# A change to a kernel

A Trainium2 kernel in Tile for eight cores. Each change is traced through the code before it is run; then its result is given, and at the end why.

## The inputs

From the reference program:

~~~python
kernel_name = 'mk_adaln_d1_jaxref_r8_43ea11'
~~~

The reference program's inputs, by name, type and shape, before any split over the cores:

~~~text
L0_attn_x: bfloat16 [4, 512, 256]
L0_attn_wq: bfloat16 [256, 256]
L0_attn_wk: bfloat16 [256, 64]
L0_attn_wv: bfloat16 [256, 64]
L0_attn_wo: bfloat16 [256, 256]
L0_ffn_gate_w: bfloat16 [16, 256]
L0_ffn_expert_up_w: bfloat16 [16, 352, 256]
L0_ffn_expert_down_w: bfloat16 [16, 256, 176]
L0_ffn_shared_up_w: bfloat16 [704, 256]
L0_ffn_shared_down_w: bfloat16 [256, 352]
L0_c: bfloat16 [4, 256]
L0_wmod: bfloat16 [256, 1536]
~~~

## The kernel

This version passes the check below.

~~~python
import contextlib
import math
import ml_dtypes
import numpy as np
import concourse.bass as bass
from concourse import mybir
from concourse.kernels.custom_comms.operand import get_peer_info
from concourse.libnrt import PhysicalAddress, logical_to_physical_core_id
ACT = mybir.ActivationFunctionType
ALU = mybir.AluOpType
AX = mybir.AxisListType
BF = mybir.dt.bfloat16
F32 = mybir.dt.float32
REPEAT = 2
HALF = (slice(0, 128), slice(128, 256))
GROUPS = [list(range(8))]
def input_shard_spec():
    return {
        "L0_attn_x": (("core_a", "core_b"), None, None),
        "L0_c": (("core_a", "core_b"), None),
    }
def _tables():
    f = np.arange(64)[None, :]
    p = np.arange(128)[:, None]
    masks = np.stack([2 * f + j >= p for j in range(2)]).astype(np.float32)
    ident = np.eye(128, dtype=np.float32)
    ones8 = np.zeros((128, 4, 32), np.float32)
    for i in range(4):
        ones8[:, i, 8 * i : 8 * i + 8] = 1
    key = np.arange(256)[None, :]
    caps = np.stack([np.where(key <= 2 * p + j, 3.3e38, -3.3e38) for j in range(2)]).astype(np.float32)
    b = ml_dtypes.bfloat16
    return masks.astype(b), ident.astype(b), ones8.reshape(128, 128).astype(b), caps.astype(b)
def kernel(tc, ins, outs):
    nc = tc.nc
    out = outs[0]
    x, c = ins["L0_attn_x"], ins["L0_c"]
    wq, wk, wv, wo = (ins["L0_attn_" + n] for n in ("wq", "wk", "wv", "wo"))
    gate_w, eu, ed = ins["L0_ffn_gate_w"], ins["L0_ffn_expert_up_w"], ins["L0_ffn_expert_down_w"]
    su, sd, wmod = ins["L0_ffn_shared_up_w"], ins["L0_ffn_shared_down_w"], ins["L0_wmod"]
    np_mask, np_id, np_ones8, np_cap = _tables()
    d_mask, d_id = nc.inline_tensor(np_mask, name="t_mask"), nc.inline_tensor(np_id, name="t_id")
    d_ones8 = nc.inline_tensor(np_ones8, name="t_ones")
    d_cap = nc.inline_tensor(np_cap, name="t_cap")
    with (
        tc.sbuf_pool(name="w", bufs=1) as w,
        tc.sbuf_pool(name="st", bufs=4) as st,
        tc.sbuf_pool(name="pp", bufs=8) as pp,
        tc.tile_pool(name="dp", bufs=1, space=bass.MemoryType.DRAM) as dp,
        tc.psum_pool(name="ps", bufs=3) as ps,
        tc.psum_pool(name="pm", bufs=2) as pm,
        contextlib.ExitStack() as es,
    ):
        ET = mybir.EngineType
        es.enter_context(tc.manual_schedule(engines={ET.PE, ET.Activation, ET.DVE, ET.Pool, ET.SP}))
        def S():
            return ps.tile([128, 2, 512], F32, name="s")
        def M(dt=F32):
            return pm.tile([128, 512 if dt == F32 else 1024], dt, name="m")
        xa = w.tile([128, 4, 256], BF, name="xa")
        xv = x[0].rearrange("(k p) d -> p k d", p=128)
        cT = w.tile([128, 2], BF, name="cT")
        wm = w.tile([128, 2, 1536], BF, name="wm")
        wmv = wmod[:, :].rearrange("(k p) n -> p k n", p=128)
        ident = w.tile([128, 128], BF, name="ident")
        ones8 = w.tile([128, 4, 32], BF, name="ones8")
        wqs = w.tile([128, 2, 288], BF, name="wqs")
        nc.vector.memzero(wqs[:, :, 256:288])
        wks = w.tile([128, 2, 64], BF, name="wks")
        wkp = w.tile([128, 2, 8, 32], BF, name="wkp")
        wvs = w.tile([128, 2, 64], BF, name="wvs")
        wos = w.tile([128, 2, 256], BF, name="wos")
        wog = w.tile([128, 2, 256], BF, name="wog")
        mask = w.tile([128, 64], BF, name="mask")
        cap = w.tile([128, 256], BF, name="cap")
        xo = w.tile([128, 2, 256], BF, name="xo")
        wdT = w.tile([128, 9, 256], BF, name="wdT")
        cwB = w.tile([128, 2, 22, 128], BF, name="cwB")
        edt = cwB[:].rearrange("p q c n -> p (q c n)")[:, 0:4352].unsqueeze(1)
        gwT = w.tile([128, 2, 16], BF, name="gwT")
        suT = w.tile([128, 2, 704], BF, name="suT")
        euT = w.tile([128, 2, 5632], BF, name="euT")
        edT = w.tile([128, 1, 4096], BF, name="edT")
        nc.sync.dma_start(out=xa[:, 0:2], in_=xv[:, 0:2])
        nc.scalar.dma_start(out=cT[:], in_=c[0].rearrange("(k p) -> p k", p=128))
        nc.gpsimd.dma_start(out=ident[:], in_=d_id[:, :])
        nc.gpsimd.dma_start(out=ones8[:].rearrange("p a b -> p (a b)"), in_=d_ones8[:, :])
        nc.sync.dma_start(out=xa[:, 2:4], in_=xv[:, 2:4])
        nc.scalar.dma_start(out=wm[:, :, 0:512], in_=wmv[:, :, 0:512])
        nc.sync.dma_start(out=wks[:], in_=wk[:, :].rearrange("(k p) n -> p k n", p=128))
        nc.sync.dma_start(out=wqs[:, :, 0:256], in_=wq[:, :].rearrange("(k p) n -> p k n", p=128))
        nc.sync.dma_start(out=wvs[:], in_=wv[:, :].rearrange("(k p) n -> p k n", p=128))
        j = nc.sync.partition_id() % 2
        nc.sync.dma_start(out=mask[:], in_=d_mask[bass.ds(j, 1)].squeeze(0))
        nc.sync.dma_start(out=xo[:], in_=x[0].rearrange("(t p two) d -> two p t d", two=2, p=128)[bass.ds(j, 1)].squeeze(0))
        nc.sync.dma_start(out=wm[:, :, 512:1536], in_=wmv[:, :, 512:1536])
        nc.sync.dma_start(out=wos[:], in_=wo[:, :].rearrange("(k p) n -> p k n", p=128))
        nc.sync.dma_start(out=cap[:], in_=d_cap[bass.ds(j, 1)].squeeze(0))
        nc.sync.dma_start_transpose(out=gwT[:], in_=gate_w[:, :])
        nc.sync.dma_start_transpose(out=suT[:], in_=su[:, :])
        nc.sync.dma_start_transpose(out=euT[:], in_=eu[:, :, :].flatten_outer_dims())
        nc.sync.dma_start_transpose(out=edT[:], in_=ed[:, :, :].flatten_outer_dims()[:, 0:128])
        nc.sync.dma_start_transpose(out=wdT[:, 6:8], in_=sd[:, 0:256])
        nc.sync.dma_start_transpose(out=edt[:, :, 4096:4352], in_=sd[:, 224:352])
        nc.sync.dma_start_transpose(out=edt[:, :, 0:4096], in_=ed[:, :, :].flatten_outer_dims()[:, 48:176])
        nc.sync.dma_start(out=wdT[0:96, 8], in_=edt[32:128, 0, 4096:4352])
        tails = edt[80:128, 0, 0:4096].rearrange("p (h e d) -> p h e d", h=2, e=8)
        packed = wdT[:, 0:6].rearrange("p (h c) d -> p h c d", h=2)
        for e in range(8):
            r0 = e * 48
            while r0 < e * 48 + 48:
                r1 = min(e * 48 + 48, (r0 // 128 + 1) * 128)
                n = r1 - r0
                nc.sync.dma_start(
                    out=packed[r0 % 128 : r0 % 128 + n, :, r0 // 128], in_=tails[r0 - e * 48 : r1 - e * 48, :, e]
                )
                r0 = r1
        warm = w.tile([128, 512], BF, name="warm")
        nc.vector.memzero(warm[:])
        dum = w.tile([128, 2], F32, name="dum")
        nc.scalar.activation(dum[:], warm[:, 0:2], ACT.Exp)
        nc.vector.memzero(wkp[:])
        ebase = w.tile([128, 16], F32, name="ebase")
        mhalf = w.tile([128, 4], F32, name="mhalf")
        onec = w.tile([128, 1], BF, name="onec")
        nc.gpsimd.memset(onec[:], 1.0)
        gs = w.tile([128, 2, 8], F32, name="gs")
        cwb = w.tile([128, 2, 128], BF, name="cwb")
        nc.gpsimd.memset(mhalf[:], -0.5)
        nc.gpsimd.memset(ebase[:], math.e)
        nc.gpsimd.memset(gs[:], -1e30)
        nc.gpsimd.memset(cwb[:], 0.0)
        vpad = w.tile([128, 4, 8, 160], BF, name="vpad")
        nc.vector.memzero(vpad[:, 0:2].rearrange("p k g c -> p (k g c)").bitcast(F32))
        nc.gpsimd.memset(vpad[:, 2:4].rearrange("p k g c -> p (k g c)").bitcast(F32), 0.0)
        pw = M()
        def dummies(n):
            for _ in range(n):
                nc.tensor.matmul(pw[:], lhsT=warm[:, 0:128], rhs=warm[:], start=True, stop=True)
        dummies(11)
        jpe = nc.tensor.partition_id() % 2
        sc = w.tile([128, 2], F32, name="sc")
        nc.scalar.activation(sc[:], cT[:], ACT.Exp, scale=-1.0)
        scb = w.tile([128, 2, 128], BF, name="scb")
        scv = w.tile([128, 2], BF, name="scv")
        def silu_c():
            nc.vector.tensor_scalar_add(sc[:], sc[:], 1.0)
            yield
            nc.vector.reciprocal(sc[:], sc[:])
            yield
            nc.vector.tensor_mul(scv[:], sc[:], cT[:])
            yield
        mods = w.tile([128, 8], F32, name="mods")
        def mod_mm(m0):
            p = M()
            for a in range(2):
                for dc in range(2):
                    for k in range(2):
                        o = (m0 + a) * 256 + dc * 128
                        nc.tensor.matmul(
                            p[:, 2 * a + dc : 2 * a + dc + 1], lhsT=wm[:, k, o : o + 128], rhs=scv[:, k : k + 1],
                            start=(k == 0), stop=(k == 1),
                        )
            return p
        def mod_evac(dst, p):
            nc.vector.tensor_copy(dst[:, 0:2], p[:, 0:2])
            nc.vector.tensor_scalar_add(dst[:, 2:4], p[:, 2:4], 1.0)
        def ln_stats(src, n, more=lambda: None):
            stt = st.tile([128, n, 6], F32, name="lnst")
            agg = st.tile([128, n, 2], F32, name="lnag")
            for b in range(n):
                nc.vector.bn_stats(out=stt[:, b], in_=src[:, b])
            more()
            for b in range(n):
                nc.vector.bn_aggr(out=agg[:, b], in_=stt[:, b])
            more()
            rs = st.tile([128, n], F32, name="lnrs")
            nc.vector.tensor_scalar_add(rs[:], agg[:, :, 1], 1e-5)
            nc.gpsimd.tensor_tensor(rs[:], rs[:], mhalf[:, 0:n], op=ALU.pow)
            return agg, rs
        def ln_norm(dst, src, n, agg, rs):
            for b in range(n):
                nc.vector.tensor_scalar(
                    dst[:, b], src[:, b], agg[:, b, 0:1], rs[:, b : b + 1], op0=ALU.subtract, op1=ALU.mult
                )
        xn = w.tile([128, 4, 256], BF, name="xn")
        hT = w.tile([128, 2, 256, 2], BF, name="hT")
        hflat = hT[:].rearrange("p c f two -> p c (f two)")
        QT = w.tile([128, 2, 2, 4, 128], BF, name="QT")
        KT = w.tile([128, 2, 512], BF, name="KT")
        def h_transpose(hf):
            if hf == 0:
                pt = ps.tile([128, 2, 1024], BF, name="s")
            else:
                pt = M(BF)[:].rearrange("p (c n) -> p c n", c=2)
            for dc in range(2):
                for kb in range(2):
                    nc.tensor.transpose(
                        pt[:, dc, kb * 128 : (kb + 1) * 128],
                        xn[:, 2 * hf + kb, dc * 128 : (dc + 1) * 128], ident[:],
                    )
            return pt
        def h_evac(hf, pt, dc, eng):
            o, i = hflat[:, dc, hf * 256 : (hf + 1) * 256], pt[:, dc, 0:256]
            if eng == "v":
                nc.vector.tensor_scalar(o, i, mods[:, 2 + dc : 3 + dc], mods[:, dc : dc + 1], op0=ALU.mult, op1=ALU.add)
            else:
                nc.scalar.activation(o, i, ACT.Identity, scale=mods[:, 2 + dc : 3 + dc], bias=mods[:, dc : dc + 1])
        def qk_mm(hf, t):
            p = S()
            for k in range(2):
                nc.tensor.matmul(
                    p[0:128, 1, 0:256], lhsT=wkp[:, k, 4 * t : 4 * t + 4].rearrange("p g d -> p (g d)")[:, 0:128],
                    rhs=hflat[:, k, hf * 256 : (hf + 1) * 256], start=(k == 0), stop=(k == 1),
                )
            for i in range(4):
                o = t * 128 + i * 8
                for k in range(2):
                    nc.tensor.matmul(
                        p[0:128, 0, i * 128 : (i + 1) * 128], lhsT=wqs[:, k, o : o + 128],
                        rhs=hT[:, k, hf * 128 : (hf + 1) * 128, bass.ds(jpe, 1)].squeeze(2),
                        start=(k == 0), stop=(k == 1),
                    )
            return p
        def kB_mm():
            p = M()
            for t in range(2):
                for k in range(2):
                    nc.tensor.matmul(
                        p[0:128, t * 256 : (t + 1) * 256],
                        lhsT=wkp[:, k, 4 * t : 4 * t + 4].rearrange("p g d -> p (g d)")[:, 0:128],
                        rhs=hflat[:, k, 256:512], start=(k == 0), stop=(k == 1),
                    )
            return lambda: nc.vector.tensor_copy(KT[0:128, :, 256:512], p[0:128].rearrange("p (t n) -> p t n", t=2))
        def qB_mm(t):
            p = M()
            for i in range(4):
                o = t * 128 + i * 8
                for k in range(2):
                    nc.tensor.matmul(
                        p[0:128, i * 128 : (i + 1) * 128], lhsT=wqs[:, k, o : o + 128],
                        rhs=hT[:, k, 128:256, bass.ds(jpe, 1)].squeeze(2), start=(k == 0), stop=(k == 1),
                    )
            return lambda: nc.vector.tensor_copy(QT[0:128, 1, t].rearrange("p i q -> p (i q)"), p[0:128])
        def k_evac(hf, t, p):
            nc.vector.tensor_copy(KT[0:128, t, hf * 256 : (hf + 1) * 256], p[0:128, 1, 0:256])
        def q_evac(hf, t, p, eng):
            f = nc.vector.tensor_copy if eng == "v" else nc.scalar.copy
            f(QT[0:128, hf, t].rearrange("p i q -> p (i q)"), p[0:128, 0])
        def v_mm(hf):
            pv = M()
            for kb in range(2):
                for k in range(2):
                    nc.tensor.matmul(
                        pv[:, kb * 64 : (kb + 1) * 64],
                        lhsT=hflat[:, k, (2 * hf + kb) * 128 : (2 * hf + kb + 1) * 128], rhs=wvs[:, k],
                        start=(k == 0), stop=(k == 1),
                    )
            return pv
        def v_evac(hf, pv):
            vc = st.tile([128, 16, 8], BF, name="vc")
            nc.vector.tensor_copy(vc[:].rearrange("p a d -> p (a d)"), pv[:, 0:128])
            nc.gpsimd.tensor_copy(
                vpad[:, 2 * hf : 2 * hf + 2].rearrange("p k g (i c) -> p (k g) i c", c=40)[:, :, :, 0:8],
                vc[:].unsqueeze(2).broadcast_to((128, 16, 4, 8)),
            )
        scale = 1.0 / math.sqrt(8)
        yT = w.tile([128, 2, 2, 128], BF, name="yT")
        def scores(hf, t, kb, mid, pre):
            nq = 64 if kb == 2 * hf + 1 else 128
            ss = []
            for rp in range(2):
                s = S()
                ss.append(s)
            for _ in range(REPEAT if nq == 128 else 1):
                for r in range(4):
                    nc.tensor.matmul(
                        ss[r // 2][:, r % 2, 0 : 4 * nq], lhsT=KT[32 * r : 32 * r + 32, t, kb * 128 : (kb + 1) * 128],
                        rhs=QT[32 * r : 32 * r + 32, hf, t, :, 128 - nq : 128], start=True, stop=True,
                    )
            if pre is not None:
                pre()
            res = []
            for rp in range(2):
                P = pp.tile([128, 2, 512], BF, name="P")
                nc.scalar.activation(P[:, :, 0 : 4 * nq], ss[rp][:, :, 0 : 4 * nq], ACT.Exp, scale=scale)
                if kb >= 2 * hf:
                    pd = P[:, :, 0 : 4 * nq].rearrange("p c (h q) -> p c h q", q=nq)[:, :, :, 0:64]
                    nc.vector.tensor_tensor(
                        pd, pd, mask[:].unsqueeze(1).unsqueeze(1).broadcast_to((128, 2, 4, 64)), op=ALU.mult
                    )
                res.append(P)
                if rp == 0 and mid is not None:
                    mid()
            return res
        def pv(hf, t, kb, Ps, nd, first, last):
            nq = 64 if kb == 2 * hf + 1 else 128
            for i in range(4):
                for a in range(2):
                    for r in range(4):
                        lhsT = vpad[:, kb, 4 * t + r, 32 * i : 32 * i + 32] if a == 0 else ones8[:, i]
                        nc.tensor.matmul(
                            nd[32 * r : 32 * r + 32, a * 256 + 128 - nq : a * 256 + 128], lhsT=lhsT,
                            rhs=Ps[r // 2][:, r % 2, i * nq : (i + 1) * nq],
                            start=(first and i == 0 and a == 0), stop=(last and i == 3),
                            tile_position=(0, 32 * r), skip_group_check=True,
                        )
        stray = w.tile([128, 4, 128], BF, name="stray")
        safe = w.tile([1, 2], mybir.dt.int32, name="safe")
        def check_range(hf):
            pk = M()
            for t in range(2):
                nc.tensor.matmul(pk[0:1, 0:128], lhsT=onec[:], rhs=stray[:, 2 * hf + t], start=(t == 0), stop=(t == 1))
            cnt = st.tile([1, 1], F32, name="cnt")
            nc.vector.tensor_reduce(cnt[:], pk[0:1, 0:128], axis=AX.X, op=ALU.add)
            nc.vector.tensor_scalar(safe[:, hf : hf + 1], cnt[:], 0.0, None, op0=ALU.is_equal)
        def load_ok(hf):
            return nc.values_load(
                safe[:, hf : hf + 1], min_val=0, max_val=1,
                skip_runtime_bounds_check_because="a comparison result, 0 or 1",
            )
        yrow = w.tile([128, 2, 128], BF, name="yrow")
        def safe_attention(hf, ok, more=None):
            nk = 256 * (hf + 1)
            with tc.If(ok < 1, preferred_fallthrough_block=True):
                b0 = M()
                b1 = M() if hf else b0
                sc0 = b0[:, 0:nk]
                pt = b1[:, 256 : 256 + nk // 2].bitcast(BF)
                py = b1[:, 240:248] if hf else b0[:, 400:408]
                with tc.For_i(0, 4) as i:
                    qi = st.tile([128, 2, 128], BF, name="f_q")
                    nc.vector.tensor_copy(qi[:], QT[:, hf, :, bass.ds(i, 1)].squeeze(2))
                    for t in range(2):
                        for r in range(4):
                            nc.tensor.matmul(
                                sc0, lhsT=qi[32 * r : 32 * r + 32, t],
                                rhs=KT[32 * r : 32 * r + 32, t, 0:nk], start=True, stop=True,
                            )
                            sm = st.tile([128, 512], F32, name="f_s")
                            nc.vector.tensor_tensor(sm[:, nk - 256 : nk], sc0[:, nk - 256 : nk], cap[:], op=ALU.min)
                            if hf:
                                nc.vector.tensor_copy(sm[:, 0:256], sc0[:, 0:256])
                            mx = st.tile([128, 1], F32, name="f_m")
                            nc.vector.tensor_reduce(mx[:], sm[:, 0:nk], axis=AX.X, op=ALU.max)
                            nc.vector.tensor_scalar(sm[:, 0:nk], sm[:, 0:nk], mx[:], scale, op0=ALU.subtract, op1=ALU.mult)
                            pr = st.tile([128, 512], BF, name="f_p")
                            nc.gpsimd.tensor_tensor(
                                pr[:, 0:nk], ebase[:, 0:1].broadcast_to((128, nk)), sm[:, 0:nk], op=ALU.pow
                            )
                            dn = st.tile([128, 1], F32, name="f_d")
                            nc.vector.tensor_reduce(dn[:], pr[:, 0:nk], axis=AX.X, op=ALU.add)
                            nc.vector.reciprocal(dn[:], dn[:])
                            for kb in range(nk // 128):
                                nc.tensor.transpose(
                                    pt[:, kb * 128 : (kb + 1) * 128], pr[:, kb * 128 : (kb + 1) * 128], ident[:]
                                )
                            pT = st.tile([128, 512], BF, name="f_pt")
                            nc.vector.tensor_copy(pT[:, 0:nk], pt[:, 0:nk])
                            for kb in range(nk // 128):
                                nc.tensor.matmul(
                                    py, lhsT=pT[:, kb * 128 : (kb + 1) * 128], rhs=vpad[:, kb, 4 * t + r, 0:8],
                                    start=(kb == 0), stop=(kb == nk // 128 - 1),
                                )
                            nc.vector.tensor_scalar(
                                yrow[:, t, bass.ds(32 * r + 8 * i, 8)], py, dn[:], None, op0=ALU.mult
                            )
                for t in range(2):
                    nc.tensor.transpose(pt[:, t * 128 : (t + 1) * 128], yrow[:, t], ident[:])
                nc.vector.tensor_copy(yT[:, :, hf], pt[:, 0:256].rearrange("p (t n) -> p t n", t=2))
                if more is not None:
                    more()
        def normalize(hf, t, nd, between=lambda: None):
            rec = st.tile([128, 128], F32, name="rec")
            nc.vector.reciprocal(rec[:], nd[:, 256:384])
            between()
            nc.vector.tensor_mul(yT[:, t, hf], nd[:, 0:128], rec[:])
            clip = st.tile([128, 128], F32, name="clip")
            def in_range():
                eng = nc.vector if (hf, t) == (1, 1) else nc.gpsimd
                eng.tensor_scalar(clip[:], rec[:], 1e20, 1e-25, op0=ALU.min, op1=ALU.max)
                eng.tensor_tensor(stray[:, 2 * hf + t], clip[:], rec[:], op=ALU.subtract)
            state["chk"].append(in_range)
        steps = []
        for hf in range(2):
            for t in range(2):
                kbs = [0, 1] if hf == 0 else [2, 3, 0, 1]
                for n, kb in enumerate(kbs):
                    steps.append((hf, t, kb, n == 0, n == len(kbs) - 1))
        state = {"pend": [], "nd": None, "chk": [], "later": False}
        def range_ops():
            while state["chk"]:
                state["chk"].pop(0)()
        def flush_pv(keep):
            while len(state["pend"]) > keep:
                hf, t, kb, first, last, Ps = state["pend"].pop(0)
                if first:
                    state["nd"] = M()
                pv(hf, t, kb, Ps, state["nd"], first, last)
                if last and state["later"]:
                    state["norm"] = (hf, t, state["nd"])
                elif last:
                    normalize(hf, t, state["nd"])
        def att_step(n, mid=None, pre=None, lag=2):
            hf, t, kb, first, last = steps[n]
            state["pend"].append((hf, t, kb, first, last, scores(hf, t, kb, mid, pre)))
            flush_pv(lag)
        mods2 = w.tile([128, 4], F32, name="mods2")
        grow = w.tile([128, 2, 256], F32, name="grow")
        gtl = w.tile([128, 2, 16, 48], BF, name="gtl")
        utl = w.tile([128, 2, 16, 48], BF, name="utl")
        sel = w.tile([128, 22 * 128], BF, name="sel")
        def prep_mods():
            mod_evac(mods2, mod_mm(3))
        def prep_row(a):
            m = (2, 5)[a]
            pg = M()
            for k in range(2):
                nc.tensor.matmul(
                    pg[:, 0:256], lhsT=scb[:, k], rhs=wm[:, k, m * 256 : (m + 1) * 256], start=(k == 0), stop=(k == 1)
                )
            g = st.tile([128, 256], F32, name="gfl")
            gsg = st.tile([128, 256], F32, name="gsg")
            gab = st.tile([128, 256], F32, name="gab")
            if a:
                nc.scalar.activation(g[:], pg[:, 0:256], ACT.Copy, scale=2.0)
            else:
                nc.vector.tensor_scalar_mul(g[:], pg[:, 0:256], 2.0)
            yield
            nc.vector.tensor_scalar(gsg[:], g[:], 0.0, 0.5, op0=ALU.is_ge, op1=ALU.subtract)
            nc.vector.scalar_tensor_tensor(gab[:], g[:], -1.0, g[:], op0=ALU.mult, op1=ALU.max)
            nc.vector.scalar_tensor_tensor(grow[:, a], gab[:], 0.5, gsg[:], op0=ALU.max, op1=ALU.mult)
        def prep_pool():
            nc.gpsimd.tensor_copy(
                sel[:, 0:2048].rearrange("p (e n) -> p e n", n=128), ident[:, 0:16].unsqueeze(2).broadcast_to((128, 16, 128))
            )
            nc.gpsimd.tensor_copy(
                sel[:, 2048:2816].rearrange("p (e n) -> p e n", n=48), ident[:, 0:16].unsqueeze(2).broadcast_to((128, 16, 48))
            )
        def prep_tails(k):
            euv = euT[:].rearrange("p k (e i) -> p k e i", e=16)
            nc.gpsimd.tensor_copy(gtl[:, k], euv[:, k, :, 128:176])
            nc.gpsimd.tensor_copy(utl[:, k], euv[:, k, :, 304:352])
        def prep_wo():
            nc.gpsimd.tensor_tensor(wog[:], wos[:], grow[:, 0].unsqueeze(1).broadcast_to((128, 2, 256)), op=ALU.mult)
        gtf, utf = gtl[:].rearrange("p k e i -> p k (e i)"), utl[:].rearrange("p k e i -> p k (e i)")
        x2 = w.tile([128, 2, 256], F32, name="x2")
        xn2 = w.tile([128, 2, 256], BF, name="xn2")
        h2T = w.tile([128, 2, 2, 128], BF, name="h2T")
        cwT = w.tile([128, 2, 128], BF, name="cwT")
        cwE = dp.tile([768, 128], BF, name="cwE")
        cwD = [dp.tile([16, 128], BF, name=f"cwD{q}") for q in range(2)]
        def spread_main(q):
            nc.sync.dma_start(out=cwD[q][:], in_=cwT[0:16, q])
            if q == 0:
                nc.sync.dma_start(
                    out=cwE[:].rearrange("(e r) n -> e r n", r=48),
                    in_=cwT[0:16, q].unsqueeze(1).broadcast_to((16, 48, 128)),
                )
            for a in (0, 8):
                nc.sync.dma_start(
                    out=cwB[:, q, a : a + 8].rearrange("p a b -> p (a b)"),
                    in_=cwD[q][a : a + 8].rearrange("a b -> (a b)").unsqueeze(0).broadcast_to((128, 1024)),
                )
            if q == 0:
                nc.sync.dma_start(out=cwB[:, q, 16:22], in_=cwE[:].rearrange("(c p) n -> p c n", p=128))
        def post(q):
            po = M()
            for t in range(2):
                nc.tensor.matmul(po[:, 0:256], lhsT=yT[:, t, q], rhs=wog[:, t], start=(t == 0), stop=(t == 1))
            yield
            nc.vector.tensor_add(x2[:, q], po[:, 0:256], xo[:, q])
            yield
            yield
            stt = st.tile([128, 6], F32, name="lnst2")
            agg = st.tile([128, 2], F32, name="lnag2")
            rs = st.tile([128, 1], F32, name="lnrs2")
            nc.vector.bn_stats(out=stt[:], in_=x2[:, q])
            yield
            nc.vector.bn_aggr(out=agg[:], in_=stt[:])
            yield
            nc.vector.tensor_scalar_add(rs[:], agg[:, 1:2], 1e-5)
            nc.gpsimd.tensor_tensor(rs[:], rs[:], mhalf[:, 0:1], op=ALU.pow)
            yield
            nc.vector.tensor_scalar(xn2[:, q], x2[:, q], agg[:, 0:1], rs[:], op0=ALU.subtract, op1=ALU.mult)
            yield
            pt = M(BF)
            for dc in range(2):
                nc.tensor.transpose(pt[:, dc * 128 : (dc + 1) * 128], xn2[:, q, dc * 128 : (dc + 1) * 128], ident[:])
            yield
            for dc in range(2):
                nc.vector.tensor_scalar(
                    h2T[:, q, dc], pt[:, dc * 128 : (dc + 1) * 128], mods2[:, 2 + dc : 3 + dc], mods2[:, dc : dc + 1],
                    op0=ALU.mult, op1=ALU.add,
                )
            yield
        def gate_a(q):
            pl = M()
            for dc in range(2):
                nc.tensor.matmul(pl[:, 0:16], lhsT=h2T[:, q, dc], rhs=gwT[:, dc], start=(dc == 0), stop=(dc == 1))
            return pl
        def gate_x(q, pl):
            lg = pl[:, 0:16]
            mx = st.tile([128, 1], F32, name="mx")
            nc.vector.tensor_reduce(mx[:], lg, axis=AX.X, op=ALU.max)
            lm = st.tile([128, 16], F32, name="lm")
            nc.vector.tensor_scalar(lm[:], lg, mx[:], None, op0=ALU.subtract)
            ex = st.tile([128, 16], F32, name="ex")
            nc.gpsimd.tensor_tensor(ex[:], ebase[:], lm[:], op=ALU.pow)
            return lm, ex
        def gate_b(q, lm, ex):
            nc.vector.tensor_reduce(gs[:, q, 0:4], lm[:].rearrange("p (g e) -> p g e", g=4), axis=AX.X, op=ALU.max)
            yield
            m8 = st.tile([128, 8], F32, name="m8")
            gr = st.tile([128, 8], F32, name="gr")
            nc.vector.max(m8[:], gs[:, q])
            nc.vector.memset(m8[:, 2:8], 1.0)
            yield
            nc.vector.match_replace(gr[:], m8[:], gs[:, q], 2.0)
            yield
            nc.vector.tensor_scalar(gr[:, 0:4], gr[:, 0:4], 2.0, -1e30, op0=ALU.not_equal, op1=ALU.mult)
            yield
            msk = st.tile([128, 16], F32, name="msk")
            nc.vector.tensor_tensor(
                msk[:].rearrange("p (g e) -> p g e", g=4), gr[:, 0:4].unsqueeze(2).broadcast_to((128, 4, 4)),
                lm[:].rearrange("p (g e) -> p g e", g=4), op=ALU.add,
            )
            yield
            e8 = st.tile([128, 8], F32, name="e8")
            er = st.tile([128, 16], F32, name="er")
            nc.vector.max(e8[:], msk[:])
            nc.vector.memset(e8[:, 4:8], 1.0)
            yield
            nc.vector.match_replace(er[:], e8[:], msk[:], 2.0)
            yield
            sm = st.tile([128, 1], F32, name="sm")
            nc.vector.tensor_reduce(sm[:], ex[:], axis=AX.X, op=ALU.add)
            cw = st.tile([128, 16], F32, name="cw")
            ws = st.tile([128, 1], F32, name="ws")
            nc.vector.scalar_tensor_tensor(
                cw[:], er[:], 2.0, ex[:], op0=ALU.is_equal, op1=ALU.mult, accum_out=ws[:]
            )
            yield
            yield
            nc.vector.scalar_tensor_tensor(ws[:], sm[:], 1e-20, ws[:], op0=ALU.mult, op1=ALU.add)
            yield
            nc.vector.reciprocal(ws[:], ws[:])
            yield
            nc.vector.tensor_scalar(cwb[:, q, 0:16], cw[:], ws[:], None, op0=ALU.mult)
            yield
        def gate_c(q):
            pc = M(BF)
            nc.tensor.transpose(pc[:, 0:128], cwb[:, q], ident[:])
            return lambda: nc.vector.tensor_copy(cwT[:, q], pc[:, 0:128])
        def spread(q, c0, vec=False):
            n = min(8, 22 - c0)
            pb = S()
            for cc in range(n):
                o = (c0 + cc) * 128
                nc.tensor.matmul(
                    pb[:, cc // 4, (cc % 4) * 128 : (cc % 4 + 1) * 128], lhsT=sel[:, o : o + 128], rhs=cwT[:, q],
                    start=True, stop=True,
                )
            (nc.vector.tensor_copy if vec else nc.scalar.copy)(
                cwB[:, q, c0 : c0 + n].rearrange("p a b -> p (a b)"), pb[:].rearrange("p a b -> p (a b)")[:, 0 : n * 128]
            )
        shared = [(suT, cc * 128, suT, 352 + cc * 128, wdT[: 96 if cc == 2 else 128, 6 + cc], None) for cc in range(3)]
        main = [(euT, e * 352, euT, e * 352 + 176, edT[:, 0, e * 256 : (e + 1) * 256], e) for e in range(16)]
        tail = [(gtf, cc * 128, utf, cc * 128, wdT[:, cc], 16 + cc) for cc in range(6)]
        order = [shared[2]] + shared[0:2] + main + tail
        groups = [order[0:1]] + [order[a : a + 4] for a in range(1, 25, 4)]
        mine = w.tile([128, 2, 256], BF, name="mine")
        avs, late = {}, {}
        def up(q, n, via_act=False, at=None, mid=None):
            g = groups[n]
            m = 96 if len(g) == 1 else 128
            gu = S()
            for b, ch in enumerate(g):
                for a in range(2):
                    for k in range(2):
                        src, o = ch[2 * a], ch[2 * a + 1]
                        po = a * 256 + (b % 2) * 128
                        nc.tensor.matmul(
                            gu[0:m, b // 2, po : po + 128], lhsT=src[:, k, o : o + m], rhs=h2T[:, q, k],
                            start=(k == 0), stop=(k == 1),
                        )
                if b == at:
                    mid()
            sg = pp.tile([128, 4, 128], BF, name="sg")
            if (q, n) not in avs:
                avs[q, n] = pp.tile([128, 4, 128], BF, name="av", bufs=14)
            av = avs[q, n]
            nb = len(g)
            hb = (nb + 1) // 2
            wd = min(nb, 2) * 128
            sgv = sg[:].rearrange("p (h b) t -> p h (b t)", h=2)
            avv = av[:].rearrange("p (h b) t -> p h (b t)", h=2)
            nc.scalar.activation(sgv[0:m, 0:hb, 0:wd], gu[0:m, 0:hb, 0:wd], ACT.Silu)
            uv = gu[0:m, 0:hb, 256 : 256 + wd]
            if via_act:
                ub = pp.tile([128, 4, 128], BF, name="ub")
                uv = ub[:].rearrange("p (h b) t -> p h (b t)", h=2)[0:m, 0:hb, 0:wd]
                nc.scalar.copy(uv, gu[0:m, 0:hb, 256 : 256 + wd])
            late[q, n] = lambda: nc.vector.tensor_mul(avv[0:m, 0:hb, 0:wd], sgv[0:m, 0:hb, 0:wd], uv)
        def gated(q, n):
            late[q, n]()
        def weigh(q, n, eng):
            g, av = groups[n], avs[q, n]
            rt = [b for b in range(len(g)) if g[b][5] is not None]
            if rt:
                b0, c0 = rt[0], g[rt[0]][5]
                eng.tensor_tensor(
                    av[:, b0 : len(g)], av[:, b0 : len(g)], cwB[:, q, c0 : c0 + len(rt)], op=ALU.mult
                )
        accs = {}
        def acc(q):
            if q not in accs:
                accs[q] = [M()] * 2 if q == 0 else [S()[:, 0], S()[:, 0]]
            return accs[q]
        def down(q, n, h, stop=False):
            a = acc(q)
            g = groups[n]
            m = 96 if len(g) == 1 else 128
            for b, ch in enumerate(g):
                for cols, t in ((slice(0, 256), a[0]),) if h is None else ((HALF[h], a[h]),):
                    nc.tensor.matmul(
                        t[:, cols], lhsT=avs[q, n][0:m, b], rhs=ch[4][0:m, cols],
                        start=(n == 0 and b == 0), stop=(stop and b == 3),
                    )
        def finish(q, h=None):
            cols = slice(0, 256) if h is None else HALF[h]
            yq = st.tile([128, 256], F32, name="yq")
            nc.vector.tensor_mul(yq[:, cols], accs[q][h or 0][:, cols], grow[:, 1, cols])
            nc.vector.tensor_add(mine[:, q, cols], yq[:, cols], x2[:, q, cols])
        got = [w.tile([128, 8, 256], BF, name=f"got{q}") for q in range(2)]
        def collect(q):
            ov = out[:, :, :].rearrange("b (t p two) d -> t p b two d", two=2, t=2)[q]
            recv = cc.sems[q]
            for arm in tc.SwitchCoreId([mybir.EngineType.Pool], n=128):
                rank = arm.logical % 8
                cores = [
                    PhysicalAddress.from_phys(
                        logical_to_physical_core_id(arm.logical - rank + r, arm.node_id_4), node_id=arm.node_id_4
                    )
                    for r in range(8)
                ]
                if rank:
                    peer = get_peer_info(cores[rank], cores[0])
                    cc.remote_dma(
                        got[q][:, rank], mine[:, q], remote_sem=recv, pid=peer.peer_pid,
                        routing_id=peer.peer_routing_id, dma_engine_mask=peer.peer_dma_mask,
                    )
                else:
                    total = sum(get_peer_info(cores[r], cores[0]).peer_dma_mask.bit_count() for r in range(1, 8))
                    cc.wait_inc(recv, total, acquire=[got[q][:]])
            gv = got[q][:].rearrange("p (b two) d -> p b two d", two=2)
            nc.sync.dma_start(out=ov[:, 0, 0], in_=mine[:, q])
            nc.scalar.dma_start(out=ov[:, 0, 1], in_=gv[:, 0, 1])
            nc.sync.dma_start(out=ov[:, 1:4], in_=gv[:, 1:4])
        def nx(g, n):
            for _ in range(n):
                next(g, None)
        csil = silu_c()
        stA = ln_stats(xa[:, 0:2], 2, lambda: nx(csil, 1))
        nx(csil, 1)
        stB = ln_stats(xa[:, 2:4], 2)
        pmod = mod_mm(0)
        nc.gpsimd.tensor_copy(wkp[:, :, :, 0:8], wks[:].rearrange("p k (g d) -> p k g d", d=8))
        ln_norm(xn[:, 0:2], xa[:, 0:2], 2, *stA)
        mod_evac(mods, pmod)
        ptA = h_transpose(0)
        h_evac(0, ptA, 0, "v")
        h_evac(0, ptA, 1, "a")
        ln_norm(xn[:, 2:4], xa[:, 2:4], 2, *stB)
        pA0 = qk_mm(0, 0)
        k_evac(0, 0, pA0)
        q_evac(0, 0, pA0, "a")
        pvA = v_mm(0)
        pA1 = qk_mm(0, 1)
        v_evac(0, pvA)
        ptB = h_transpose(1)
        k_evac(0, 1, pA1)
        q_evac(0, 1, pA1, "v")
        h_evac(1, ptB, 0, "v")
        h_evac(1, ptB, 1, "v")
        nc.gpsimd.tensor_copy(scb[:], scv[:].unsqueeze(2).broadcast_to((128, 2, 128)))
        prep_pool()
        evs = []
        att_step(0, lambda: kB_mm()())
        ev = qB_mm(0)
        att_step(1)
        ev()
        pvB = v_mm(1)
        v_evac(1, pvB)
        att_step(2)
        att_step(3)
        att_step(4)
        att_step(5, lambda: qB_mm(1)(), lag=3)
        att_step(6)
        r0 = prep_row(0)
        att_step(7, pre=prep_mods)
        nx(r0, 1)
        range_ops()
        def pre8():
            check_range(0)
            nx(r0, 1)
        att_step(8, pre=pre8)
        ok0 = load_ok(0)
        safe_attention(0, ok0)
        prep_wo()
        prep_tails(0)
        r1 = prep_row(1)
        p0 = post(0)
        state["later"] = True
        att_step(9)
        state["later"] = False
        att_step(10, pre=lambda: nx(p0, 1), lag=3)
        normalize(*state["norm"], between=lambda: nx(p0, 1))
        nx(p0, 4)
        prep_tails(1)
        nx(p0, 1)
        att_step(11, lag=4)
        flush_pv(1)
        nx(p0, 2)
        range_ops()
        nc.scalar.activation(dum[:], warm[:, 0:2], ACT.Silu)
        gp, dv = nc.gpsimd, nc.vector
        p1 = post(1)
        flush_pv(0)
        up(0, 0)
        s0 = gate_x(0, gate_a(0))
        g0 = gate_b(0, *s0)
        nx(g0, 1)
        gated(0, 0)
        up(0, 1, via_act=True)
        nx(p1, 1)
        nx(g0, 1)
        nx(p1, 2)
        range_ops()
        gated(0, 1)
        up(0, 2, via_act=True)
        nx(p1, 1)
        nx(g0, 1)
        nx(p1, 1)
        nx(g0, 1)
        nx(p1, 1)
        nx(g0, 1)
        up(0, 3, via_act=True)
        check_range(1)
        gated(0, 2)
        nx(p1, 1)
        nx(g0, 4)
        up(0, 4, via_act=True)
        up(0, 5, via_act=True)
        nx(p1, 2)
        def guard1():
            for q in range(2):
                nc.gpsimd.memset(got[q][:].rearrange("p r d -> p (r d)").bitcast(F32), 0.0)
            ok1 = load_ok(1)
            safe_attention(1, ok1, lambda: nx(post(1), 20))
        up(0, 6, via_act=True, at=2, mid=guard1)
        pl = gate_a(1)
        nx(g0, 3)
        up(1, 0, via_act=True)
        gc = gate_c(0)
        s1 = gate_x(1, pl)
        gated(0, 3)
        gc()
        spread_main(0)
        gated(0, 4)
        g1 = gate_b(1, *s1)
        nx(g1, 2)
        up(1, 1, via_act=True)
        nx(g1, 1)
        gated(0, 5)
        nx(r1, 1)
        nx(g1, 2)
        gated(0, 6)
        cc = es.enter_context(
            tc.collective(replica_groups=GROUPS, shared_outs=[got[0][:], got[1][:]], sems=2)
        )
        cc.wait_entry_barrier(synchronizes=[got[0][:], got[1][:]])
        nx(g1, 1)
        gated(1, 0)
        up(1, 2, via_act=True)
        gated(1, 1)
        nx(g1, 20)
        up(1, 3)
        gated(1, 2)
        weigh(0, 2, gp)
        weigh(0, 3, gp)
        weigh(0, 4, gp)
        down(0, 0, None)
        def spread1():
            gc = gate_c(1)
            gc()
            spread_main(1)
            gated(1, 3)
            weigh(0, 1, dv)
        up(1, 4, at=2, mid=spread1)
        nx(r1, 1)
        gated(1, 4)
        weigh(0, 5, dv)
        up(1, 5)
        down(0, 1, None)
        gated(1, 5)
        up(1, 6)
        down(0, 2, None)
        spread(1, 16)
        gated(1, 6)
        weigh(0, 6, dv)
        down(0, 3, None)
        down(0, 5, None)
        down(0, 4, None)
        down(0, 6, None, stop=True)
        weigh(1, 6, dv)
        weigh(1, 1, dv)
        weigh(1, 2, dv)
        finish(0)
        weigh(1, 4, gp)
        collect(0)
        weigh(1, 5, dv)
        weigh(1, 3, dv)
        for n in (0, 6, 1, 2, 5):
            down(1, n, 0)
            down(1, n, 1)
        for h in range(2):
            down(1, 3, h)
            down(1, 4, h, stop=True)
            finish(1, h)
        collect(1)
        es.close()
~~~

## The check

Each version is built for the chip and then run in the instruction-level simulator with its race detector on. The run must end, and the outputs must be finite and agree with the reference within bounds. A version can fail by a data race, a semaphore race, a deadlock, NaN or inf, wrong values, a read of memory that it has not written, or a refusal by the build. The simulator fills memory that was never written with NaN and refuses most reads of bytes that still belong to an earlier tile. Tile gives a tile its slot at its first write; tiles of one tag take their slots in the order in which the code first writes them, while other ready work may be reordered; a deadlock over slots is found when the kernel is built. The race detector takes semaphore waits and drains, with what follows from them, as order. Queue order serves between TensorE's matmuls and transposes, except in the row-tile case below; on another engine it does not order a compute instruction's write after an earlier compute instruction's read, whatever the distance. It also counts as data races, when nothing orders them, two engines on one PSUM bank and 32-partition quadrant, reads included; two matmuls from different row tiles of one tiling mode into one bank and quadrant; and two Pool instructions in which different Q7 cores both read or both write the same 16 partitions, the cores being counted from each operand's start partition. A wait on an engine's compute instruction covers its earlier compute instructions. Most reads of SBUF or PSUM bytes last written under another tensor's name are refused, padding included.

## Change 1, to the kernel above

~~~diff
--- before.py
+++ after.py
@@ -268,31 +268,34 @@
         yT = w.tile([128, 2, 2, 128], BF, name="yT")
         def scores(hf, t, kb, mid, pre):
             nq = 64 if kb == 2 * hf + 1 else 128
+            nt = 1 if nq == 64 else 2
             ss = []
-            for rp in range(2):
+            for _ in range(nt):
                 s = S()
                 ss.append(s)
+            def part(tiles, r):
+                return tiles[0][:, r // 2, (r % 2) * 256 : (r % 2 + 1) * 256] if nt == 1 else tiles[r // 2][:, r % 2]
             for _ in range(REPEAT if nq == 128 else 1):
                 for r in range(4):
                     nc.tensor.matmul(
-                        ss[r // 2][:, r % 2, 0 : 4 * nq], lhsT=KT[32 * r : 32 * r + 32, t, kb * 128 : (kb + 1) * 128],
+                        part(ss, r), lhsT=KT[32 * r : 32 * r + 32, t, kb * 128 : (kb + 1) * 128],
                         rhs=QT[32 * r : 32 * r + 32, hf, t, :, 128 - nq : 128], start=True, stop=True,
                     )
             if pre is not None:
                 pre()
             res = []
-            for rp in range(2):
+            for rp in range(nt):
                 P = pp.tile([128, 2, 512], BF, name="P")
-                nc.scalar.activation(P[:, :, 0 : 4 * nq], ss[rp][:, :, 0 : 4 * nq], ACT.Exp, scale=scale)
+                nc.scalar.activation(P[:], ss[rp][:], ACT.Exp, scale=scale)
                 if kb >= 2 * hf:
-                    pd = P[:, :, 0 : 4 * nq].rearrange("p c (h q) -> p c h q", q=nq)[:, :, :, 0:64]
+                    pd = P[:].rearrange("p c (h q) -> p c h q", q=nq)[:, :, :, 0:64]
                     nc.vector.tensor_tensor(
-                        pd, pd, mask[:].unsqueeze(1).unsqueeze(1).broadcast_to((128, 2, 4, 64)), op=ALU.mult
+                        pd, pd, mask[:].unsqueeze(1).unsqueeze(1).broadcast_to((128, 2, 512 // nq, 64)), op=ALU.mult
                     )
                 res.append(P)
                 if rp == 0 and mid is not None:
                     mid()
-            return res
+            return [part(res, r) for r in range(4)]
         def pv(hf, t, kb, Ps, nd, first, last):
             nq = 64 if kb == 2 * hf + 1 else 128
             for i in range(4):
@@ -301,7 +304,7 @@
                         lhsT = vpad[:, kb, 4 * t + r, 32 * i : 32 * i + 32] if a == 0 else ones8[:, i]
                         nc.tensor.matmul(
                             nd[32 * r : 32 * r + 32, a * 256 + 128 - nq : a * 256 + 128], lhsT=lhsT,
-                            rhs=Ps[r // 2][:, r % 2, i * nq : (i + 1) * nq],
+                            rhs=Ps[r][:, i * nq : (i + 1) * nq],
                             start=(first and i == 0 and a == 0), stop=(last and i == 3),
                             tile_position=(0, 32 * r), skip_group_check=True,
                         )
~~~

### Trace

1. The hunks, in order.
   - `nt = 1 if nq == 64 else 2`: the number of score tiles, tag "s" (three slots of two banks).
   - `for _ in range(nt)`: a diagonal step with `nq == 64` takes one "s" tile instead of two.
   - `part(tiles, r)`: picks the region of row group r. For `nt == 1` this is `[:, r // 2, (r % 2) * 256 : ...]` of one tile, else a whole bank `[:, r % 2]` of tile `r // 2`.
   - The score matmul writes `part(ss, r)`.
   - The exp/mask loop runs `nt` times over whole `P` tiles (tag "P", eight slots), with mask broadcast `512 // nq`.
   - The return value becomes four APs, and `pv` reads `Ps[r][:, i * nq : ...]`.

2. When does `nt == 1` occur? `nq` is 64 where `kb == 2 * hf + 1`. With hf 0, kbs [0, 1], that is steps 1 and 3. With hf 1, kbs [2, 3, 0, 1], kb 3 is steps 5 and 9. All four are called through `att_step` outside any `tc.If`, so the branch runs on every core.

3. Shapes of the score matmul for `nq == 64`. The rhs `QT[32r:32r+32, hf, t, :, 64:128]` has 4 × 64 = 256 columns, and the output slice has 256. Slot r = 0 is bank 0 columns 0–255, r = 1 is bank 0 columns 256–511, r = 2 is bank 1 columns 0–255, r = 3 is bank 1 columns 256–511. For `nq == 128` the slice is 512 columns, each r in a bank of its own as before. Shapes and byte ranges agree, and no columns overlap.

4. Accumulate flags with two groups in one bank. Every matmul is `start=True, stop=True` with K = 32 in one instruction. The start of r = 1 clears the written bits of bank 0, but not the data of r = 0, as the Trainium skill's PSUM page states; nothing accumulates on r = 0 afterwards, since the repeat count is 1 for `nq == 64`. So the values survive the flags.

5. Does the sharing of a bank bring another conflict? The operand is `lhsT=KT[32 * r : 32 * r + 32, ...]`, so r selects rows 32r to 32r+31 of the array: the Trainium skill's TensorE page takes the row tile from where `lhsT` and `rhs` start in SBUF. r = 0 is row tile 0, r = 1 is row tile 32, with 128 output columns in both, hence one tiling mode. The output of each covers partitions 0–127, thus all four quadrants.
   - Step 1, first trip: r = 0 writes bank 0 of the tile, quadrants 0–3, from row tile 0.
   - Next trip: r = 1 writes bank 0, quadrants 0–3, from row tile 32.
   - r = 2 and r = 3 do likewise in bank 1 from row tiles 64 and 96.

6. What orders r = 0 before r = 1? The loop body holds only `nc.tensor.matmul`. There is no other engine's instruction between them that r = 1 depends on: `pre()` comes after the loop, and the ACT exp after that. Both matmuls read KT and QT, which are already written, and both wait for at most the same slot release. Queue order is what is left, and that does not serve across row tiles. The Trainium skill's PSUM page says two TensorE writes from different row tiles of one tiling mode into one bank and quadrant collide, disjoint columns or not, since the collision is by bank × quadrant; with 256 columns each they overlap in time, the TensorE page giving a start distance of about 4 ns.

7. Was the pair apart earlier? `ss[r // 2][:, r % 2, 0 : 4 * nq]` sent r = 0 to bank 0 and r = 1 to bank 1 of the first tile, r = 2 and 3 to the two banks of the second: four row tiles, four banks. The unused half of each bank was the price of the separation, and the change spends it. `safe_attention` does write one `sc0` from several r, but there the DVE reads of `sc0`, followed by the softmax chain and the transposes of `pr`, sit between consecutive r, and the rewriting matmul must wait for the DVE reads. No such chain sits here.

8. The exp and mask. `P[:]` and `ss[rp][:]` are both [128, 2, 512], fully written: for `nt == 1` four parts of 256 fill both banks; for `nt == 2` two banks of 512. No unwritten read. The mask view for q = 64 is (128, 2, 8, 64) and the broadcast is 512 // 64 = 8; for q = 128 it is (128, 2, 4, 64). They match.

9. `pv`'s indices. For `nq == 64`, `Ps[r]` is 256 wide and i = 0, 3 read 0–63 and 192–255; for 128 it is 512 wide and i = 3 reads 384–511. `Ps` holds r's own scores in both layouts. These matmuls write `nd` with K = 128 at column tiles `(0, 32 * r)`, different quadrants, one row tile; untouched.

10. Slots. A diagonal step now uses one "s" and one "P" slot less than before, so no wait over slots is added. `mid()` still runs once, after the first exp and mask; for `nt == 1` that is simply after the only one. This closes with room to spare.

11. Weighing. Values, shapes, flags and slots come out right, so wrong numbers or a refusal have nothing printed to rest on. The finding of steps 5 and 6 holds on every schedule: matmuls of row tiles 0 and 32 in succession into one bank and all four quadrants, ordered by the queue alone, first in attention step 1. The forecast is that the race detector reports a PSUM bank conflict between those two TensorE writes.

Verdict before the run: it fails with a data race (chance of passing: 4 in 100).

### Result

The version failed with a data race.

~~~text
concourse.bass_interp.WorkerRaceCondition: Worker process crashed during simulation: 1 (exit code 1), 2 (exit code 1), 3 (exit code 1), 4 (exit code 1), 5 (exit code 1), 6 (exit code 1), 7 (exit code 1), 8 (exit code 1)
Worker 1 raised bass_rust.PsumBankConflict: PSUM bank conflict (core 0): PE WRITE(s_347) and the earlier PE WRITE(s_347) both use PSUM bank 2, partitions 0-31, and nothing orders them: the earlier instruction is PE instruction #144 and engine PE is only synchronized with PE instructions through #102. PSUM collision: two Tensor Engine matmuls from different row tiles (stationary operands at SBUF partitions 0 and 32, tiling mode 32x128) write the same PSUM bank quadrant (partitions 0-127 and 0-127) without ordering. The PE array runs different row tiles of one tiling mode concurrently; on trn2 t [cut]
Prior Instruction I-348 :  PE Matmult out=[dt.float32@s_347_set:[[1024, 128], [1, 256]]] in=[dt.bfloat16@QT_207_set+64:[[2048, 32], [128, 4], [1, 64]], dt.bfloat16@KT_208_set+128:[[1024, 32], [1, 128]]] start_tensor_calc=True stop_tensor_calc=True tile_size=(32, 128) tile_position=(0, 0) ldweights=False  layer=timed_kernel
Current Instruction I-349 :  PE Matmult out=[dt.float32@s_347_set+256:[[1024, 128], [1, 256]]] in=[dt.bfloat16@QT_207_set+65600:[[2048, 32], [128, 4], [1, 64]], dt.bfloat16@KT_208_set+32896:[[1024, 32], [1, 128]]] start_tensor_calc=True stop_tensor_calc=True tile_size=(32, 128) tile_position=(32, 0) ldweights=False  layer=timed_kernel
Prior Instruction Traceback:
File "kernel.py", line 694, in kernel
att_step(1)
File "kernel.py", line 409, in att_step
state["pend"].append((hf, t, kb, first, last, scores(hf, t, kb, mid, pre)))
File "kernel.py", line 280, in scores
nc.tensor.matmul(
~~~

## Trying a fix

Steps 5 and 6 found it: instructions I-348 and I-349 in `att_step(1)` are r = 0 and r = 1, stationary operands at partitions 0 and 32, columns 0 and 256 of one bank of `s_347`. PE is synchronized only through #102, before #144.

~~~diff
--- before.py
+++ after.py
@@ -275,5 +275,5 @@
                 ss.append(s)
             def part(tiles, r):
-                return tiles[0][:, r // 2, (r % 2) * 256 : (r % 2 + 1) * 256] if nt == 1 else tiles[r // 2][:, r % 2]
+                return tiles[0][:, r % 2, (r // 2) * 256 : (r // 2 + 1) * 256] if nt == 1 else tiles[r // 2][:, r % 2]
             for _ in range(REPEAT if nq == 128 else 1):
                 for r in range(4):
@@ -282,4 +282,6 @@
                         rhs=QT[32 * r : 32 * r + 32, hf, t, :, 128 - nq : 128], start=True, stop=True,
                     )
+                    if nt == 1 and r == 1:
+                        nc.vector.tensor_copy(ss[0][:, :, 256:257], ss[0][:, :, 0:1])
             if pre is not None:
                 pre()
~~~

The first two row groups now take separate banks. The vector copy reads both results and writes one column per bank that r = 2 and r = 3 overwrite, so both directions are byte dependencies and PE waits through DVE. One score tile, one `P` and one exp remain. `part` maps scores and `P` alike. The risk is a hidden fault in the new column write or in the changed slot rotation; both look harmless. Chance of passing: 88 in 100.

The patched version passed the check.

The pass bears out that one score tile, one `P` and one exp suffice on the steps with `nq == 64` once the row groups sharing a bank are ordered; the patched version was not run on a chip. The patch cures the fault: r = 2 waits through the vector copy, which waits for r = 0 and 1. It gives up an unbroken run of four matmuls there and adds one DVE instruction on each of the four steps with `nq == 64`. No run tested the remapping or the copy alone.

## Why change 1 failed

The deciding rule is on the PSUM page that step 6 names: matmuls from different row tiles of one tiling mode must not write one bank and quadrant unordered, even at disjoint columns. Before the change each row group had a bank of its own.

The fault is real on the chip: the PSUM page records error 1004 on trn2 for such writes at four or more fp32 columns per matmul, and these have 256.

The trace in hindsight. The forecast was right. Steps 5 and 6 decided it, and step 7 correctly gives the protection in the passing code.

The failing run stopped at the second matmul of the first `nq == 64` step and so left the values of steps 4, 8 and 9 unchecked. A deadlock over slots, the matter of step 10, would have been found when the kernel was built, and that build went through. The patched version keeps their shapes, flags, mask views and slot counts, with another placement of the row groups, and its pass agrees with them.

To carry over. When matmul outputs are packed closer in PSUM, list for each bank and quadrant the SBUF start partitions of the stationary operands that write it; disjoint columns and queue order do not protect two different row tiles of one tiling mode, while a wait between their writes does.
